# A change to a kernel

A Trainium2 kernel in raw Bass. Each change is traced through the code before it is run; then its result is given, and at the end why.

## The inputs

From the reference program:

~~~python
kernel_name = 'mk_gnn_ffn_d1_gnn_r8_42f988'
_drawn_inputs = setup_inputs
def setup_inputs(seed: int=0):
    np.random.seed(seed)
    _w = jnp.asarray
    def _rec_inputs():
        import jax
        import jax.numpy as jnp
        _gk = jax.random.key(seed)
        x = -0.0006008 + 1.001 * jax.random.normal(jax.random.fold_in(_gk, 1), (6250, 256), jnp.float32)
        src = jax.random.randint(jax.random.fold_in(_gk, 2), (100000,), 0, 6250, jnp.int32)
        dst = jax.random.randint(jax.random.fold_in(_gk, 3), (100000,), 0, 6250, jnp.int32)
        _o = jnp.argsort(dst, stable=True)
        src = src[_o]
        dst = dst[_o]
        return (x, src, dst)
    x, src, dst = _rec_inputs()
    def _L0_gnn_setup():
        import jax, jax.numpy as jnp
        import numpy as np
        N_NODES = 1250
        key = jax.random.key(seed)
        k1, k2, k3, k4 = jax.random.split(key, 4)
        h = jax.random.normal(k1, (N_NODES, 256), dtype=jnp.float32)
        edge_index = jax.random.randint(k2, (2, 40000), 0, N_NODES, dtype=jnp.int64)
        W = jax.random.normal(k3, (256, 512), dtype=jnp.float32) * (1.0 / np.sqrt(512.0))
        b = jax.random.normal(k4, (256,), dtype=jnp.float32) * 0.01
        return {'h': h, 'edge_index': edge_index, 'W': W, 'b': b}
    _L0_gnn_all = _L0_gnn_setup()
    _L0_gnn_in = {k: v for k, v in _L0_gnn_all.items() if k in ('W', 'b')}
    del _L0_gnn_all
    def _L0_ffn_setup():
        import jax, jax.numpy as jnp
        import numpy as np
        E = 8
        K = 2
        D = 256
        H = 512
        DOUT = 256
        EPS = 1e-05
        key = jax.random.key(seed)
        ks = jax.random.split(key, 9)
        s = 0.02
        return {'x': jax.random.normal(ks[0], (4, 1024, D), jnp.float32), 'gamma': 1.0 + 0.05 * jax.random.normal(ks[1], (D,), jnp.float32), 'beta': 0.05 * jax.random.normal(ks[2], (D,), jnp.float32), 'Wr': 0.01 * jax.random.normal(ks[3], (D, E), jnp.float32), 'br': jnp.zeros((E,), jnp.float32), 'W1': s * jax.random.normal(ks[4], (E, D, H), jnp.float32), 'b1': s * jax.random.normal(ks[5], (E, H), jnp.float32), 'W2': s * jax.random.normal(ks[6], (E, H, DOUT), jnp.float32), 'b2': s * jax.random.normal(ks[7], (E, DOUT), jnp.float32)}
    _L0_ffn_all = _L0_ffn_setup()
    _L0_ffn_in = {k: v for k, v in _L0_ffn_all.items() if k in ('gamma', 'beta', 'Wr', 'br', 'W1', 'b1', 'W2', 'b2')}
    del _L0_ffn_all
    return {'x': x, 'src': src, 'dst': dst, 'L0_gnn_W': _L0_gnn_in['W'], 'L0_gnn_b': _L0_gnn_in['b'], 'L0_ffn_gamma': _L0_ffn_in['gamma'], 'L0_ffn_beta': _L0_ffn_in['beta'], 'L0_ffn_Wr': _L0_ffn_in['Wr'], 'L0_ffn_br': _L0_ffn_in['br'], 'L0_ffn_W1': _L0_ffn_in['W1'], 'L0_ffn_b1': _L0_ffn_in['b1'], 'L0_ffn_W2': _L0_ffn_in['W2'], 'L0_ffn_b2': _L0_ffn_in['b2']}
def setup_inputs(seed=0):
    import zlib
    import numpy as np
    out = dict(_drawn_inputs(seed))
    spreads = {'L0_ffn_br': (0.0, 0.1)}
    factors = {'L0_gnn_b': 7.441,
     'L0_ffn_gamma': 7.443,
     'L0_ffn_beta': 6.444,
     'L0_ffn_b1': 8.0,
     'L0_ffn_b2': 5.237}
    for name, (base, spread) in spreads.items():
        noise = np.random.default_rng([zlib.crc32(name.encode()), seed]).standard_normal(out[name].shape)
        drawn = base * np.exp(spread * noise) if base else spread * noise
        out[name] = jnp.asarray(drawn.astype(out[name].dtype))
    for name, factor in factors.items():
        out[name] = (out[name] * factor).astype(out[name].dtype)
    return out
~~~

## The kernel

This version passes the check below. Parts that the changes do not touch are left out, as marked.

~~~python
import concourse.bass as bass
from concourse import mybir
F32 = mybir.dt.float32
BF16 = mybir.dt.bfloat16
I32 = mybir.dt.int32
U32 = mybir.dt.uint32
ALU = mybir.AluOpType
ACT = mybir.ActivationFunctionType
AX_X = mybir.AxisListType.X
ds = bass.ds
P = 128
EPS = 1e-5
class Signal:
    def __init__(self, nc, name):
        self.sem = nc.alloc_semaphore(name)
    def up(self, instruction):
        instruction.then_inc(self.sem, 1)
    def wait(self, engine, item=0):
        if item >= 0:
            engine.wait_ge(self.sem, item + 1)
class Own:
    def __init__(self, nc, name, engine):
        self.sem, self.engine, self.count = nc.alloc_semaphore(name), engine, 0
    def up(self, instruction):
        instruction.then_inc(self.sem, 1)
        self.count += 1
    def settle(self):
        self.engine.wait_ge(self.sem, self.count)
    def then(self, instruction):
        self.up(instruction)
        self.settle()
def build(nc, x, src, dst, gnn_w, gnn_b, gamma, beta, wr, br, w1, b1, w2, b2, out):
    pe, dve, act, pool, sp = nc.tensor, nc.vector, nc.scalar, nc.gpsimd, nc.sync
    N, D = x.shape
    (E,) = src.shape
    X, _, H = w1.shape
    DO = w2.shape[2]
    DC, HC = D // P, H // P
    NT = -(-N // P)
    ET = -(-E // P)
    TAIL = N - (NT - 1) * P
    LB = 7
    NLB = NT // LB
    assert NT == LB * NLB and D == 256 and DO == D and H == 512 and X == 8
    SPR = 17
    STEPS = ET + NT - 1
# ... lines 47 to 58 stand in the diff
    FULL_FS = FIRSTS - (FG - 1) * FS
    assert FS <= P and 0 < FULL_FS <= FS and NT + 1 <= P
    TABLE = ET + 1
    FULL_ROWS, REST = E // P, E % P
    assert FULL_ROWS == ET - 1 and REST
    NOWHERE = 2 * NT * P
    WHOLE = 512 // SPR * SPR
    GW = D + 1
    BANKS = 3
# ... lines 68 to 71 left out
    SIZES = [6, 6, 6, 5, 5, 5, 4, 3, 3, 2, 2, 1, 1]
    BATCHES = [(sum(SIZES[:b]), sum(SIZES[:b + 1])) for b in range(len(SIZES))]
    BM = max(hi - lo for lo, hi in BATCHES)
    NB = len(BATCHES)
# ... lines 76 to 83 left out
    UPTO = [0] + [max(0, -(-(2 * P * hi - SHORT) // P)) for _, hi in BATCHES[:-1]] + [ALL_TILES]
    JB = max(UPTO[b + 1] - UPTO[b] for b in range(NB))
    LISTED = [sum(-(-(UPTO[a + 1] - UPTO[a]) // 4) * 4 for a in range(b)) for b in range(NB + 1)]
# ... lines 87 to 89 left out
    def sb(name, shape, dt=F32):
        return nc.alloc_sbuf_tensor(name, shape, dt)
    def sem(name):
        return nc.alloc_semaphore(name)
    h_rows = nc.dram_tensor("h_rows", (NT * P, D), F32).ap()
    x_rows = nc.dram_tensor("x_rows", (NT * P, D), F32).ap()
    comb = nc.dram_tensor("comb", (TABLE, 2 * P), I32).ap()
    queue = nc.dram_tensor("queue", (QROWS, ROW), F32).ap()
    def at(base, offset, *shape):
        n = 1
        for s in shape:
            n *= s
        v = base[:, offset:offset + n]
        if len(shape) == 2:
            v = v.rearrange("p (a b) -> p a b", a=shape[0])
# ... lines 105 to 118 stand in the diff
    pair_t = sb("pair_t", [P, 2 * D])
    xn_t = sb("xn_t", [P, D])
# ... lines 121 to 134 stand in the diff
    served = sb("served", [P, X + 1])
    small = sb("small", [P, 6, BM])
    u1, sd2, rr, nm, dif, half = (small[:, n, :] for n in range(6))
# ... lines 138 to 143 left out
    place = sb("place", [P, 2, BM])
    place_i = sb("place_i", [P, 2, 2, BM], I32)
# ... lines 146 to 150 left out
    off_i, ew_i = sb("off_i", [P, QT], I32), sb("ew_i", [P, QT], I32)
    wcol = sb("wcol", [P, YB])
    tok_idx = sb("tok_idx", [P, YB, 2], I32)
    out_halves = out.rearrange("n (h d) -> (n h) d", h=2)
    pslot_i = sb("pslot_i", [1, X], I32)
    zcol = sb("zcol", [P, 1])
    padrow = sb("padrow", [P, ROW])
    pcol_i, step_i, qbase_i, e_idx = sb("pcol_i", [P, 1], I32), sb("step_i", [P, GB], I32), sb("qbase_i", [P, X], I32), sb("e_idx", [P, GB], I32)
    bound = sb("bound", [P, 2])
    xall, o = at(region, 0, NT, D)
    hst = [None, None]
# ... lines 162 to 167 stand in the diff
    fst_i, o = at(wflat, 0, FG)
# ... lines 169 to 178 stand in the diff
    tab_i, o = at(eflat, 0, GB, 2 * P)
    tab_f, o = at(eflat, o, GB, 2 * P)
    tab_i = tab_i.bitcast(I32)
    pflat = pay[:, :, :, :].rearrange("p a b c -> p (a b c)")
    wg_sb, o = at(pflat, 0, 2, 2 * D)
    pad_d, o = at(pflat, o, P)
    pad_s, o = at(pflat, o, P)
    rstd, o = at(pflat, o, NT)
    nmr, o = at(pflat, o, NT)
    sd, o = at(pflat, o, NLB, LB)
    mvh, o = at(pflat, o, NLB * LB, 2)
    diag, o = at(pflat, o, NT)
    less, o = at(pflat, o, NT)
    order, o = at(pflat, o, NT)
    counts, o = at(pflat, o, 2)
# ... lines 194 to 199 stand in the diff
    step_col, o = at(pflat, o, GB)
    w128, o = at(pflat, o, GB)
    e_col, o = at(pflat, o, GB)
    pad_d, pad_s = pad_d.bitcast(I32), pad_s.bitcast(I32)
    assert o <= 2 * BM * ROW
    grow, o = at(wflat, 0, RING, GW)
    hot, o = at(wflat, o, SPR, P)
# ... lines 207 to 217 left out
    psum = [nc.alloc_psum_tensor(f"psum{n}", [P, 512], F32) for n in range(8)]
    STEP_BANKS, PAIR, ROUTE, TURN, HID, COUNT = psum[0:3], psum[3], psum[4], psum[5], psum[6], psum[7]
    s_fst, s_dst, s_src, s_pads, s_gw, s_small, s_tail = (sem(n) for n in ("s_fst", "s_dst", "s_src", "s_pads", "s_gw", "s_small", "s_tail"))
    s_x = [sem(f"s_x{b}") for b in range(NLB)]
    s_hst = [sem("s_hst0"), sem("s_hst1")]
    s_tab, s_xrows, s_w1, s_w2 = sem("s_tab"), sem("s_xrows"), sem("s_w1"), sem("s_w2")
    got = [sem(f"got{k}") for k in range(RING)]
    s_own = sem("s_own")
    s_out = [sem(f"s_out{b}") for b in range(NB)]
    s_sent = [sem(f"s_sent{b}") for b in range(NB)]
# ... lines 228 to 235 stand in the diff
    dst_f, src_f, dst_t, src_t, rel_up, srcs_up, ring_ones, acc_zero = (
        Signal(nc, n) for n in ("dst_f", "src_f", "dst_t", "src_t", "rel_up", "srcs_up", "ring_ones", "acc_zero"))
    summed, added, hot_up = Signal(nc, "summed"), Signal(nc, "added"), Signal(nc, "hot_up")
    deg_up, agg_up, pair_up, pair_cp, prod_up, x1_up = (Signal(nc, n) for n in ("deg_up", "agg_up", "pair_up", "pair_cp", "prod_up", "x1_up"))
    var_up, sd_up, rr_up, xn_up = (Signal(nc, n) for n in ("var_up", "sd_up", "rr_up", "xn_up"))
    lt_up, lt_cp, lg_up, dif_up, ex_up, both_up, rank_up, rank_cp, place_up, total_up, list_up = (
        Signal(nc, n) for n in ("lt_up", "lt_cp", "lg_up", "dif_up", "ex_up", "both_up", "rank_up", "rank_cp", "place_up", "total_up", "list_up"))
    beta_up, br_mm, b1_mm, b1_up, b1_t, b1_cp, w1_up, wr_up, padrow_up, zeros_up = (
        Signal(nc, n) for n in ("beta_up", "br_mm", "b1_mm", "b1_up", "b1_t", "b1_cp", "w1_up", "wr_up", "padrow_up", "zeros_up"))
# ... lines 245 to 263 stand in the diff
    LISTS = [t + 7 for t in CHOICE]
    SCATTER = [t + AHEAD if t + AHEAD < STEPS else max(t + 3, STEPS) for t in PLACES]
    begin_at = []
    for b in range(NB):
        t = SCATTER[b] + 2 * size(b) + 7 if SCATTER[b] < STEPS else max(PLACES[b] + 8, STEPS + 5)
        for j in range(UPTO[b], UPTO[b + 1]):
            if begin_at:
                t = max(t, begin_at[-1] + (PACE if begin_at[-1] + PACE < STEPS else 3))
# ... lines 272 to 315 left out
    def sync_head():
        for b in range(NLB):
            if b == 1:
                pads_up.wait(sp)
# ... lines 320 to 323 left out
            t0, t1 = b * LB, min((b + 1) * LB, NT - 1)
            sp.dma_start(xall[:, t0:t1, :], x[t0 * P:t1 * P, :].rearrange("(t p) d -> p t d", p=P)).then_inc(s_x[b], 16)
        tail_up.wait(sp)
        sp.dma_start(xall[0:TAIL, NT - 1, :], x[(NT - 1) * P:N, :]).then_inc(s_tail, 16)
        for b in range(NLB):
# ... lines 329 to 352 stand in the diff
                row = sp.value_load(base_row[0:1, r:r + 1], min_val=0, max_val=(NT - 1) * P)
                sp.dma_start(own[:, 0, :], h_rows[ds(row, P), :]).then_inc(s_own, 16)
                sp.dma_start(own[:, 1, :], x_rows[ds(row, P), :]).then_inc(s_own, 16)
            for r in ends(t - 9):
                x1_up.wait(sp, r)
                row = sp.value_load(base_row[0:1, r:r + 1], min_val=0, max_val=(NT - 1) * P)
                b = next(b for b in range(NB) if r < BATCHES[b][1])
                sp.dma_start(out[ds(row, P), :], acc[:, r, 0:D]).then_inc(s_out[b], 16)
# ... lines 361 to 363 left out
            if t == LISTS[NB - 2] + 2:
# ... lines 365 to 367 left out
                for g in starts:
                    row = sp.snap(g, donate=True, min_val=0, max_val=IDLE - 2 * P)
                    sp.dma_start(queue[ds(row, 2 * P), :].rearrange("(a p) d -> p a d", p=P),
                                 padrow[:, :].unsqueeze(1).broadcast_to([P, 2, ROW])).then_inc(s_pad, 16)
            for j in begins(t + FETCH):
                h, b = j % 2, batch_of(j)
                if j in UPTO:
                    list_up.wait(sp, b)
                    sp.wait_ge(s_sent[b], 16 * 2 * (BATCHES[b][1] - BATCHES[b][0]))
# ... lines 377 to 381 left out
                sp.dma_start(qrow[h], queue[ds(row, P), :]).then_inc(s_row[h], 16)
        landed(sp, ALL_TILES - 1)
        for b, (lo, hi) in enumerate(BATCHES):
            sp.wait_ge(s_out[b], 16 * (hi - lo))
    def scalar_head():
        firsts = dst[P:E:P]
        act.dma_start(fst_i[0:FS, 0:FG - 1], firsts[0:(FG - 1) * FS].rearrange("(g p) -> p g", p=FS), allow_slow_non_contiguous=True).then_inc(s_fst, 16)
        pads_up.wait(act, 1)
        act.dma_start(fst_i[0:FULL_FS, FG - 1:FG], firsts[(FG - 1) * FS:FIRSTS].unsqueeze(1), allow_slow_non_contiguous=True).then_inc(s_fst, 16)
        full = FULL_ROWS * P
        act.dma_start(comb[0:FULL_ROWS, 0:P], dst[0:full].rearrange("(a b) -> a b", b=P)).then_inc(s_dst, 16)
        act.dma_start(comb[0:FULL_ROWS, P:2 * P], src[0:full].rearrange("(a b) -> a b", b=P)).then_inc(s_src, 16)
# ... lines 394 to 404 stand in the diff
            ln_up.wait(act, b)
            if b >= 2:
                act.wait_ge(s_hst[b % 2], 16 * (b // 2))
            for j in range(LB):
# ... lines 409 to 420 stand in the diff
            for r in ends(t - 1):
                deg_up.wait(act, r)
                agg_up.up(act.activation(acc[:, r, 0:D], acc[:, r, 0:D], ACT.Identity, scale=rdeg[:, r:r + 1]))
            for r in ends(t - 4):
# ... lines 425 to 436 stand in the diff
                cols = slice(lo - BATCHES[b][0], hi - BATCHES[b][0])
                var_up.wait(act, g)
                sd_up.up(act.activation(sd2[:, cols], u1[:, cols], ACT.Sqrt))
            for g in closes(t - 12):
                b, lo, hi = GROUPS[g]
# ... lines 442 to 444 left out
                for r in range(lo, hi):
                    n = r - BATCHES[b][0]
                    xn_up.up(act.activation(pay[:, b % 2, n, 0:D], acc[:, r, 0:D], ACT.Identity, bias=nm[:, n:n + 1], scale=rr[:, n:n + 1]))
            for r in logits_at(t):
# ... lines 449 to 455 stand in the diff
                    continue
                dif_up.wait(act, b)
                n = BATCHES[b][1] - BATCHES[b][0]
                ex_up.up(act.activation(half[:, 0:n], dif[:, 0:n], ACT.Tanh, scale=0.5))
            for j in begins(t):
# ... lines 461 to 469 left out
                xt_up.up(act.copy(xt[j % 2], turned(j)[:, 0:D]))
            for j in begins(t - 3):
# ... lines 472 to 474 left out
                for k in range(HC):
                    i = act.activation(gel[j % 2][:, k * P:(k + 1) * P], hidden(j)[:, k * P:(k + 1) * P], ACT.Gelu, bias=b1_col[:, ds(e + k * X, 1)])
                gel_up.up(i)
            for j in results(t - 2):
# ... lines 479 to 488 stand in the diff
        pool.wait_ge(s_pads, 16 * 6)
        for g in range(GB):
            pool.indirect_dma_start(tab_i[0:GS, g, :], None, comb, bass.IndirectOffsetOnAxis(e_idx[0:GS, g:g + 1], 0)).then_inc(s_tab, 16)
    def gpsimd_stream():
        pool.wait_ge(s_hst[0], 16 * ((NLB + 1) // 2))
        pool.wait_ge(s_hst[1], 16 * (NLB // 2))
# ... lines 495 to 504 stand in the diff
                        if n == 0:
                            place_up.wait(pool, b)
                            if b == NB - 1:
                                pool.wait_ge(s_pad, 16 * (X + 1))
                        pool.indirect_dma_start(queue, bass.IndirectOffsetOnAxis(place_i[:, b % 2, n % 2, n // 2:n // 2 + 1], 0),
                                                pay[:, b % 2, n // 2, :], None).then_inc(s_sent[b], 16)
# ... lines 511 to 517 stand in the diff
                if j < WHOLE_ROWS:
                    landed(pool, j - 1)
                    pool.indirect_dma_start(out, bass.IndirectOffsetOnAxis(tok_idx[:, j % YB, 0:1], 0), ysb[j % YB], None,
                                            compute_op=ALU.add).then_inc(s_add, 16)
                else:
                    if j == WHOLE_ROWS:
                        landed(pool, j - 1)
                    for side in range(2):
                        if j > WHOLE_ROWS:
                            pool.wait_ge(s_half[side], 16 * (j - WHOLE_ROWS))
                        pool.indirect_dma_start(out_halves, bass.IndirectOffsetOnAxis(tok_idx[:, j % YB, side:side + 1], 0),
                                                ysb[j % YB][:, side * P:(side + 1) * P], None, compute_op=ALU.add).then_inc(s_half[side], 16)
    def tensor_head():
        consts_up.wait(pe)
        fst_up.wait(pe)
        for side in range(2):
# ... lines 534 to 539 stand in the diff
        ranked.up(pe.matmul(psum[3][0:NT, 0:2], less[0:NT, 0:NT], counts[0:NT, 0:2], start=True, stop=True))
        pe.wait_ge(s_gw, 16)
        for c in range(2 * DC):
            for o_ in range(2):
                i = pe.transpose(psum[4 + c // 2][:, (c % 2) * D + o_ * P:(c % 2) * D + (o_ + 1) * P],
                                 wg_sb[:, o_, c * P:(c + 1) * P], ident[:, :])
# ... lines 546 to 555 stand in the diff
        for g in range(GB):
            dst_f.wait(pe, g)
            i = pe.transpose(psum[4 + g // 4][:, (g % 4) * GS:(g % 4 + 1) * GS], tab_f[0:GS, g, 0:P], ident[0:GS, 0:GS])
            if g in (3, GB - 1):
                dst_t.up(i)
        for g in range(GB):
            src_f.wait(pe, g)
            i = pe.transpose(psum[6 + g // 4][:, (g % 4) * GS:(g % 4 + 1) * GS], tab_f[0:GS, g, P:2 * P], ident[0:GS, 0:GS])
            if g in (3, GB - 1):
# ... lines 565 to 581 stand in the diff
                x1_up.wait(pe, r - 1)
                for c in range(DC):
                    pe.transpose(PAIR[:, c * P:(c + 1) * P], own[:, 0, c * P:(c + 1) * P], ident[:, :])
                for c in range(DC):
                    i = pe.transpose(PAIR[:, D + c * P:D + (c + 1) * P], acc[:, r, c * P:(c + 1) * P], ident[:, :])
                pair_up.up(i)
            for r in ends(t - 6):
# ... lines 589 to 609 stand in the diff
                b1_t.up(i)
            for r in logits_at(t):
# ... lines 612 to 614 left out
                if r == BATCHES[b][0]:
                    rank_cp.wait(pe, b - 1)
                    wr_up.wait(pe)
                for c in range(DC):
                    i = pe.transpose(ROUTE[:, c * P:(c + 1) * P], pay[:, b % 2, r - BATCHES[b][0], c * P:(c + 1) * P], ident[:, :])
# ... lines 620 to 648 left out
            for j in begins(t):
# ... lines 650 to 652 left out
                if begin_at[j] >= STEPS:
                    added.wait(pe, STEPS - 1)
# ... lines 655 to 691 left out
    def vector_head():
# ... lines 693 to 699 left out
        iotas.wait(dve)
        dve.tensor_copy(iota[:, :], iota_i[:, 0:P])
        dve.tensor_copy(step_col[:, :], step_i[:, :])
        d_own.then(dve.tensor_copy(pcol[:, :], pcol_i[:, :]))
        dve.tensor_scalar(bound[:, 0:1], pcol[:, :], float(P), None, ALU.mult)
        dve.tensor_scalar(bound[:, 1:2], pcol[:, :], float(P), float(P), ALU.mult, ALU.add)
        dve.tensor_scalar(tri_b[:, :], iota[:, :], pcol[:, 0:1], None, ALU.is_gt)
        i = dve.tensor_scalar(ident[:, :], iota[:, :], pcol[:, 0:1], None, ALU.is_equal)
        d_own.up(i)
        consts_up.up(dve.memset(zcol[:, :], 0.0))
        dve.tensor_scalar(bounds[:, :], iota[:, 0:NT + 1], float(P), None, ALU.mult)
        dve.wait_ge(s_fst, 32)
# ... lines 712 to 722 stand in the diff
        spread.wait(dve, 1)
# ... lines 724 to 732 stand in the diff
        d_own.then(dve.tensor_scalar(ind_a[0:NT, :], iota_f[0:NT, :], start_rank[0:NT, 0:1], None, ALU.is_ge))
        ind_up.up(dve.scalar_tensor_tensor(ind[0:NT, :], iota_f[0:NT, :], end_col[0:NT, 0:1], ind_a[0:NT, :], ALU.is_lt, ALU.mult))
        tile_stats(2)
        placed.wait(dve, 0)
        placed_cols = psum[6][0:GS, 0:2 * GB].rearrange("p (g c) -> p c g", c=2)
        dve.tensor_copy(w128[0:GS, :], placed_cols[:, 1, :])
        d_own.then(dve.tensor_tensor(e_col[0:GS, :], placed_cols[:, 0, :], step_col[0:GS, :], ALU.add))
        eidx_up.up(dve.tensor_scalar(e_idx[0:GS, :], e_col[0:GS, :], float(ET), None, ALU.min))
        tile_stats(3)
        placed.wait(dve, 1)
        lines = WHOLE // SPR
# ... lines 744 to 749 stand in the diff
        wgt_t.wait(dve)
        for g in range(DC):
            i = dve.tensor_copy(wgt[:, 2 * g:2 * g + 2, :].rearrange("p a b -> p (a b)"), psum[4 + g][:, :])
        wgt_up.up(i)
        tile_stats(5)
        dve.wait_ge(s_tab, 16 * GB)
        for g in range(GB):
            dst_f.up(dve.tensor_scalar(tab_f[0:GS, g, 0:P], tab_i[0:GS, g, 0:P], w128[0:GS, g:g + 1], None, ALU.subtract))
# ... lines 758 to 760 left out
        for part, (lo, hi) in enumerate(((0, 4), (4, GB))):
            dst_t.wait(dve, part)
            i = dve.tensor_copy(rel[:, lo * GS:hi * GS], psum[4 + part][:, 0:(hi - lo) * GS])
        d_own.up(i)
        for part, (lo, hi) in enumerate(((0, 4), (4, GB))):
# ... lines 766 to 771 stand in the diff
        hot_up.up(dve.tensor_tensor(hot[:, k0:k0 + n, :], COUNT[:, 0:P].unsqueeze(1).broadcast_to([P, n, P]),
                                    rel[:, first:first + n].unsqueeze(2).broadcast_to([P, n, P]), ALU.is_equal))
    def route_choice(b):
        lo, hi = BATCHES[b]
        n = hi - lo
        lg_up.wait(dve, hi - 1)
        d_own.then(dve.tensor_tensor(lg[:, 0:n, :], ROUTE[:, D:D + n * X].rearrange("p (a b) -> p a b", a=n),
                                     br_bc[:, :].unsqueeze(1).broadcast_to([P, n, X]), ALU.add))
# ... lines 780 to 793 left out
    def route_places(b):
        lo, hi = BATCHES[b]
        n = hi - lo
        ex_up.wait(dve, b)
        rows = pay[:, b % 2, 0:n, :]
# ... lines 799 to 815 left out
    def tile_list(b):
        n, first, last = UPTO[b + 1] - UPTO[b], LISTED[b], b == NB - 1
# ... lines 818 to 847 left out
    def vector_stream():
# ... lines 849 to 852 left out
        padrow_up.up(dve.tensor_scalar(padrow[:, D:D + 1], pcol[:, :], float(N), None, ALU.add))
# ... lines 854 to 856 left out
        dve.tensor_scalar(trash[:, 1, :], valid[:, :], -1.0, 1.0, ALU.mult, ALU.add)
        d_own.then(dve.tensor_scalar(bound[:, 0:1], pcol[:, :], float(TRASH), None, ALU.add))
        d_own.then(dve.tensor_scalar(trash[:, 0, :], trash[:, 1, :], bound[:, 0:1], None, ALU.mult))
        d_own.then(dve.scalar_tensor_tensor(trash[:, 1, :], trash[:, 1, :], float(P), trash[:, 0, :], ALU.mult, ALU.add))
        acc_zero.wait(dve)
        d_own.then(dve.tensor_copy(COUNT[:, 0:P], iota[:, :]))
# ... lines 863 to 870 stand in the diff
                    dve.load(slot_of, slot_row[0:1, r:r + 1, 0:SPR].rearrange("p a k -> p (a k)"))
                    summed.wait(dve, t - 1)
                    one_hot(HALF, SPR - HALF, t + HALF)
                slot = dve.snap(slot_of[k], donate=True, min_val=0, max_val=NT - 1)
                sums = acc[:, ds(slot, 1), :].rearrange("p a c -> p (a c)")
                summed.wait(dve, t)
                added.wait(dve, t - 1)
                added.up(dve.tensor_tensor(sums, sums, STEP_BANKS[t % BANKS][:, 0:GW], ALU.add))
                if k == HALF - 1 and r + 1 < NT:
                    one_hot(0, HALF, (r + 1) * SPR)
# ... lines 881 to 884 left out
            for r in ends(t - 8):
                prod_up.wait(dve, r)
# ... lines 887 to 891 left out
            for g in closes(t - 9):
                b, lo, hi = GROUPS[g]
# ... lines 894 to 896 left out
            for g in closes(t - 11):
                b, lo, hi = GROUPS[g]
                cols = slice(lo - BATCHES[b][0], hi - BATCHES[b][0])
                sd_up.wait(dve, g)
                xn_up.wait(dve, BATCHES[b][0] - 1)
                d_own.then(dve.reciprocal(rr[:, cols], sd2[:, cols]))
                rr_up.up(dve.scalar_tensor_tensor(nm[:, cols], mv[:, lo:hi, 0], -1.0, rr[:, cols], ALU.mult, ALU.mult))
            if t == 30:
                dve.wait_ge(s_small, 16 * 5)
                d_own.then(dve.memset(beta_at[:, :, :], 0.0))
                for c in range(DC):
                    i = dve.tensor_copy(beta_at[:, c, 0:X * X:X + 1], bet[:, c:c + 1].broadcast_to([P, X]))
                beta_up.up(i)
            if t == 87:
                br_mm.wait(dve)
                dve.tensor_copy(br_bc[:, :], TURN[:, 0:X])
# ... lines 913 to 919 stand in the diff
            for b in range(NB):
                if t == CHOICE[b]:
# ... lines 922 to 957 left out
def kernel(**inputs):
# ... lines 959 to 969 left out
    rows = (-(-n // P) + 1) * P
# ... lines 971 to 974 left out
~~~

## The check

Each version is built for the chip and then run in the instruction-level simulator with its race detector on. The run must end, and the outputs must be finite and agree with the reference within bounds. A version can fail by a data race, a semaphore race, a deadlock, NaN or inf, wrong values, a read of memory that it has not written, or a refusal by the build. The simulator fills memory that was never written with NaN and refuses most reads of bytes that still belong to an earlier tile.

## Change 1, to the kernel above

~~~diff
--- before.py
+++ after.py
@@ -47,12 +47,15 @@
     CELLS = SPR * NT
     assert CELLS - SPR < STEPS <= CELLS
     RING = SPR
-    EARLY = 7
     HALF = 9
     LINE = 20
-    GB = 7
-    GS = CELLS // GB
-    assert GS * GB == CELLS and GS <= P
+    SHARED = NT - 1
+    BOTH = 2 * SHARED
+    TCELLS = CELLS + SHARED
+    GB = 8
+    GS = -(-TCELLS // GB)
+    LAST = GB - 1
+    assert BOTH <= GS <= P and LAST * GS <= CELLS
     FIRSTS = ET - 1
     FG = 7
     FS = -(-FIRSTS // FG)
@@ -105,14 +108,19 @@
         if len(shape) == 3:
             v = v.rearrange("p (a b c) -> p a b c", a=shape[0], b=shape[1])
         return v, offset + n
-    slot_row = sb("slot_row", [1, NT, LINE], I32)
+    singles = sb("singles", [65, NT, LINE], I32)
+    slot_row = singles[0:1, :, :]
+    gb_row = singles[32:33, :, :].rearrange("p r k -> p (r k)").bitcast(F32)[:, 0:D]
+    br_row = singles[64:65, :, :].rearrange("p r k -> p (r k)").bitcast(F32)[:, 0:X]
     region = sb("region", [P, X * DC * H + X * HC * DO])
     acc = sb("acc", [P, NT, GW])
     work = sb("work", [P, RING * GW + SPR * P])
     expert_buf = sb("expert_buf", [P, 2 * (ROW + D + H) + DC * H + YB * DO])
     pay = sb("pay", [P, 2, BM, ROW])
-    rel = sb("rel", [P, CELLS], BF16)
-    srcs = sb("srcs", [P, CELLS], I32)
+    rel = sb("rel", [P, GB * GS], BF16)
+    srcs = sb("srcs", [P, GB * GS], I32)
+    at_row = sb("at_row", [1, -(-BOTH // SPR), LINE], I32)
+    new_b = sb("new_b", [P, 1], BF16)
     b2_bc = sb("b2_bc", [P, X, DO])
     wgt = sb("wgt", [P, 2 * DC, D])
     own = sb("own", [P, 2, D])
@@ -121,14 +129,13 @@
     ident, ones, iota = sb("ident", [P, P]), sb("ones", [P, P]), sb("iota", [P, P])
     tri_b, ones_b = sb("tri_b", [P, P], BF16), sb("ones_b", [P, P], BF16)
     pcol = sb("pcol", [P, 1])
-    gb_row = sb("gb_row", [1, D])
-    base_row = sb("base_row", [1, NT], I32)
+    base_row = slot_row[:, :, SPR]
     tok, valid = sb("tok", [P, NT]), sb("valid", [P, NT])
     trash = sb("trash", [P, 2, NT])
     mv = sb("mv", [P, NT, 2])
     stats = sb("stats", [P, LB, 6])
     rdeg = sb("rdeg", [P, NT])
-    wr_sb, br_row, br_bc = sb("wr_sb", [P, DC, X]), sb("br_row", [1, X]), sb("br_bc", [P, X])
+    wr_sb, br_bc = sb("wr_sb", [P, DC, X]), sb("br_bc", [P, X])
     gam, bet = sb("gam", [P, DC]), sb("bet", [P, DC])
     b1_col = sb("b1_col", [P, HC * X])
     carry, qbase = sb("carry", [P, X]), sb("qbase", [P, X])
@@ -162,6 +169,8 @@
     hst[0], o = at(region, o, LB, D)
     hst[1], o = at(region, o, LB, D)
     assert o <= X * DC * H + X * HC * DO
+    shared, o = at(region, 0, SHARED, GW)
+    assert o <= NT * D
     w1_sb, o = at(region, 0, X, DC, H)
     w2_sb, o = at(region, o, X, HC, DO)
     wflat = work[:, :]
@@ -169,10 +178,14 @@
     fst_f, o = at(wflat, o, FG)
     bounds, o = at(wflat, o, NT + 1)
     under, o = at(wflat, o, FG, NT + 1)
-    iota_i, o = at(wflat, o, CELLS)
-    iota_f, o = at(wflat, o, CELLS)
-    ind_a, o = at(wflat, o, CELLS)
-    ind, o = at(wflat, o, CELLS)
+    iota_i, o = at(wflat, o, GB * GS)
+    iota_f, o = at(wflat, o, GB * GS)
+    ind_a, o = at(wflat, o, GB * GS)
+    ind, o = at(wflat, o, GB * GS)
+    ind_open, o = at(wflat, o, GS)
+    ind_close, o = at(wflat, o, GS)
+    ind_tile, o = at(wflat, o, GS)
+    at_f, o = at(wflat, o, BOTH)
     assert o <= RING * GW + SPR * P
     fst_i, iota_i = fst_i.bitcast(I32), iota_i.bitcast(I32)
     eflat = expert_buf[:, :]
@@ -194,6 +207,15 @@
     lohi, o = at(pflat, o, 2)
     start_rank, o = at(pflat, o, 2)
     coef, o = at(pflat, o, 2)
+    coef_open, o = at(pflat, o, 2)
+    coef_close, o = at(pflat, o, 2)
+    coef_tile, o = at(pflat, o, 2)
+    new, o = at(pflat, o, 1)
+    before, o = at(pflat, o, 2)
+    where, o = at(pflat, o, 3)
+    shared_col, o = at(pflat, o, 1)
+    edge, o = at(pflat, o, 1)
+    low, o = at(pflat, o, 1)
     sort_key, o = at(pflat, o, 1)
     rank48, o = at(pflat, o, 1)
     end_col, o = at(pflat, o, 1)
@@ -228,8 +250,8 @@
     s_pad, s_zero, s_b1 = sem("s_pad"), sem("s_zero"), sem("s_b1")
     s_row = [sem("s_row0"), sem("s_row1")]
     s_add, s_half = sem("s_add"), [sem("s_half0"), sem("s_half1")]
-    iotas, pads_up, tail_up, consts_up, fst_up, diag_up, less_up, ind_up, coef_up = (
-        Signal(nc, n) for n in ("iotas", "pads_up", "tail_up", "consts_up", "fst_up", "diag_up", "less_up", "ind_up", "coef_up"))
+    iotas, pads_up, tail_up, consts_up, fst_up, diag_up, less_up, ind_up, new_up, before_up = (
+        Signal(nc, n) for n in ("iotas", "pads_up", "tail_up", "consts_up", "fst_up", "diag_up", "less_up", "ind_up", "new_up", "before_up"))
     spread, wgt_t, ranked, placed = (Signal(nc, n) for n in ("spread", "wgt_t", "ranked", "placed"))
     eidx_up, rows_up, wgt_up, step_cols = (Signal(nc, n) for n in ("eidx_up", "rows_up", "wgt_up", "step_cols"))
     ln_var, ln_sd, ln_up, h_up = (Signal(nc, n) for n in ("ln_var", "ln_sd", "ln_up", "h_up"))
@@ -245,19 +267,25 @@
     qt_up, xt_up, w1c_up, hid_up, gel_up, y_up, row_up, yb_up, ys_up = (
         Signal(nc, n) for n in ("qt_up", "xt_up", "w1c_up", "hid_up", "gel_up", "y_up", "row_up", "yb_up", "ys_up"))
     d_own, a_own, g_own = Own(nc, "d_own", dve), Own(nc, "a_own", act), Own(nc, "g_own", pool)
+    def upto(n):
+        return BOTH + n * (STEPS - BOTH) // NT
     def ends(t):
-        return [r for r in range(NT) if (r + 1) * STEPS // NT - 1 == t]
+        return [r for r in range(NT) if upto(r + 1) - 1 == t]
+    def gathered(t):
+        return t - SHARED if t >= BOTH else t // 2 if t % 2 == 0 else None
+    def place_of(g):
+        return shared[:, g, :] if g < SHARED else grow[:, (g - SHARED) % RING, :]
     def slot_batch(r):
         return next(b for b in range(NB) if r < BATCHES[b][1])
     GROUPS = [g for b, (lo, hi) in enumerate(BATCHES) for g in ((b, lo, hi - 1), (b, hi - 1, hi)) if g[1] < g[2]]
     def closes(t):
-        return [g for g, (_, _, hi) in enumerate(GROUPS) if hi * STEPS // NT - 1 == t]
+        return [g for g, (_, _, hi) in enumerate(GROUPS) if upto(hi) - 1 == t]
     def logits_at(t):
-        return [r for _, lo, hi in GROUPS for r in range(lo, hi) if hi * STEPS // NT - 1 + 13 + 2 * (r - lo) == t]
+        return [r for _, lo, hi in GROUPS for r in range(lo, hi) if upto(hi) - 1 + 13 + 2 * (r - lo) == t]
     def size(b):
         return BATCHES[b][1] - BATCHES[b][0]
     def after(b, n):
-        return BATCHES[b][1] * STEPS // NT - 1 + n
+        return upto(BATCHES[b][1]) - 1 + n
     CHOICE = [after(b, 16) for b in range(NB)]
     RANKS = [t + 2 for t in CHOICE]
     PLACES = [t + 4 for t in CHOICE]
@@ -329,24 +357,28 @@
             h_up.wait(sp, b)
             sp.dma_start(h_rows[b * LB * P:(b + 1) * LB * P, :].rearrange("(t p) d -> p t d", p=P), hst[b % 2]).then_inc(s_hst[b % 2], 16)
         for b in range(NLB):
-            sp.dma_start(x_rows[b * LB * P:(b + 1) * LB * P, :].rearrange("(t p) d -> p t d", p=P), xall[:, b * LB:(b + 1) * LB, :]).then_inc(s_xrows, 16)
+            rows = slice(b * LB * P, min((b + 1) * LB * P, N))
+            sp.dma_start(x_rows[rows, :], x[rows, :]).then_inc(s_xrows, 16)
     def sync_stream():
         rows_up.wait(sp)
         src_t.wait(sp, 1)
         sp.dma_start(b1_sb, b1).then_inc(s_b1, 16)
         zeros_up.wait(sp)
         sp.dma_start(out[NT * P:NT * P + P, :], xn_t[:, :]).then_inc(s_zero, 16)
+        sp.dma_start(x_rows[N:NT * P, :], xn_t[0:NT * P - N, :]).then_inc(s_zero, 16)
         for t in range(-1, END):
             if t == -1:
                 sp.wait_ge(s_xrows, 16 * NLB)
+                sp.wait_ge(s_zero, 32)
                 sp.wait_ge(s_hst[0], 16 * ((NLB + 1) // 2))
                 sp.wait_ge(s_hst[1], 16 * (NLB // 2))
             for e in range(X):
-                if t == 12 + 6 * e:
+                if t == BOTH + 1 + 5 * e:
+                    summed.wait(sp, BOTH - 1)
                     sp.dma_start(w1_sb[:, e, :, :], w1[e].rearrange("(c p) h -> p c h", p=P)).then_inc(s_w1, 16)
-                if t == 64 + 6 * e:
+                if t == BOTH + 46 + 5 * e:
                     sp.dma_start(w2_sb[:, e, :, :], w2[e].rearrange("(k p) o -> p k o", p=P)).then_inc(s_w2, 16)
-            if t == 114:
+            if t == 30:
                 sp.dma_start(b2_bc[:, :, :], b2.unsqueeze(0).broadcast_to([P, X, DO])).then_inc(s_w2, 16)
             for r in [0] if t == -1 else [q + 1 for q in ends(t - 9) if q + 1 < NT]:
                 x1_up.wait(sp, r - 1)
@@ -394,11 +426,11 @@
         act.dma_start(comb[FULL_ROWS:ET, 0:REST], dst[full:E].unsqueeze(0)).then_inc(s_pads, 16)
         act.dma_start(comb[FULL_ROWS:ET, P:P + REST], src[full:E].unsqueeze(0)).then_inc(s_pads, 16)
         act.dma_start(wg_sb, gnn_w.rearrange("(o p) i -> p o i", p=P)).then_inc(s_gw, 16)
-        act.dma_start(gb_row[:, :], gnn_b.unsqueeze(0)).then_inc(s_small, 16)
+        act.dma_start(gb_row, gnn_b.unsqueeze(0)).then_inc(s_small, 16)
         act.dma_start(gam[:, :], gamma.rearrange("(c p) -> p c", p=P), allow_slow_non_contiguous=True).then_inc(s_small, 16)
         act.dma_start(bet[:, :], beta.rearrange("(c p) -> p c", p=P), allow_slow_non_contiguous=True).then_inc(s_small, 16)
         act.dma_start(wr_sb[:, :, :], wr.rearrange("(c p) e -> p c e", p=P)).then_inc(s_small, 16)
-        act.dma_start(br_row[:, :], br.unsqueeze(0)).then_inc(s_small, 16)
+        act.dma_start(br_row, br.unsqueeze(0)).then_inc(s_small, 16)
         for b in range(NLB):
             ln_var.wait(act, b)
             ln_sd.up(act.activation(sd[:, b, :], sd[:, b, :], ACT.Sqrt))
@@ -409,12 +441,10 @@
                 t = b * LB + j
                 i = act.activation(hst[b % 2][:, j, :], xall[:, t, :], ACT.Identity, bias=nmr[:, t:t + 1], scale=rstd[:, t:t + 1])
             h_up.up(i)
-            if b == NLB - 2:
+            if b == NLB - 3:
                 act.wait_ge(s_tab, 16 * GB)
                 for g in range(GB):
                     src_f.up(act.copy(tab_f[0:GS, g, P:2 * P], tab_i[0:GS, g, P:2 * P]))
-        for lo, hi in ((0, EARLY), (EARLY, NT)):
-            acc_zero.up(act.copy(acc[:, lo:hi, :], zcol[:, 0:1].unsqueeze(1).broadcast_to([P, hi - lo, GW])))
     def scalar_stream():
         expert = {}
         for t in range(END):
@@ -425,12 +455,12 @@
                 pair_up.wait(act, r)
                 prod_up.wait(act, r - 1)
                 pair_cp.up(act.copy(pair_t[:, :], PAIR[:, :]))
-            if t == 105:
+            if t == 168:
                 b1_t.wait(act)
                 b1_cp.up(act.copy(b1_col[:, :], HID[:, 0:HC * X]))
-            if 106 <= t < 106 + 3 * X and t % 3 == 106 % 3:
+            if 169 <= t < 169 + 3 * X and t % 3 == 169 % 3:
                 for c in range(DC):
-                    i = act.activation(w1_sb[:, (t - 106) // 3, c, :], w1_sb[:, (t - 106) // 3, c, :], ACT.Identity, scale=gam[:, c:c + 1])
+                    i = act.activation(w1_sb[:, (t - 169) // 3, c, :], w1_sb[:, (t - 169) // 3, c, :], ACT.Identity, scale=gam[:, c:c + 1])
                 w1_up.up(i)
             for g in closes(t - 10):
                 b, lo, hi = GROUPS[g]
@@ -449,7 +479,7 @@
                 lt_up.wait(act, r)
                 lg_up.wait(act, r - 1)
                 if r == 0:
-                    act.wait_ge(s_zero, 16)
+                    act.wait_ge(s_zero, 32)
                 lt_cp.up(act.copy(xn_t[:, :], ROUTE[:, 0:D]))
             for b in range(NB):
                 if CHOICE[b] + 1 != t:
@@ -479,10 +509,11 @@
                 yb_up.wait(act, j)
                 ys_up.up(act.activation(ysb[j % YB], ysb[j % YB], ACT.Identity, scale=wcol[:, j % YB:j % YB + 1]))
     def gpsimd_head():
-        pool.iota(iota_i, [[1, CELLS]], channel_multiplier=0)
+        pool.iota(iota_i, [[1, GB * GS]], channel_multiplier=0)
         pool.iota(pcol_i[:, :], [[0, 1]], channel_multiplier=1)
         pool.iota(step_i[:, :], [[GS, GB]], channel_multiplier=1)
         iotas.up(pool.iota(qbase_i[:, :], [[QUEUE, X]], channel_multiplier=0))
+        acc_zero.up(pool.memset(acc[:, :, :], 0.0))
         eidx_up.wait(pool)
         pool.wait_ge(s_dst, 16)
         pool.wait_ge(s_src, 16)
@@ -495,10 +526,15 @@
         srcs_up.wait(pool)
         dst_t.wait(pool)
         for t in range(END):
-            if t < STEPS:
-                summed.wait(pool, t - RING)
-                pool.indirect_dma_start(grow[:, t % RING, 0:D], None, h_rows,
-                                        bass.IndirectOffsetOnAxis(srcs[:, t:t + 1], 0)).then_inc(got[t % RING], 16)
+            g = gathered(t) if t < STEPS else None
+            if g is not None:
+                if g >= RING:
+                    pool.wait_ge(got[g % RING], 16 * (g // RING))
+                if g >= SHARED + RING:
+                    summed.wait(pool, t - RING)
+                cell_of = CELLS + g if g < SHARED else t
+                pool.indirect_dma_start(place_of(g)[:, 0:D], None, h_rows,
+                                        bass.IndirectOffsetOnAxis(srcs[:, cell_of:cell_of + 1], 0)).then_inc(got[g % RING], 16)
             for b in range(NB):
                 for n in range(2 * size(b)):
                     if t == SCATTER[b] + n:
@@ -511,7 +547,7 @@
             for j in [i for i in range(ALL_TILES) if SENT_AT[i] == t]:
                 b = batch_of(j)
                 if j in UPTO:
-                    pool.wait_ge(s_zero, 16)
+                    pool.wait_ge(s_zero, 32)
                     for a in range(b + 1):
                         pool.wait_ge(s_out[a], 16 * (BATCHES[a][1] - BATCHES[a][0]))
                 ys_up.wait(pool, j)
@@ -534,6 +570,9 @@
             for g in range(FG):
                 i = pe.matmul(psum[0][0:NT, side:side + 1], under[0:FS, g, side:side + NT], ones[0:FS, 0:1], start=(g == 0), stop=(g == FG - 1))
         spread.up(i)
+        new_up.wait(pe)
+        pe.matmul(psum[7][0:NT, 0:1], tri_b[0:NT, 0:NT], new_b[0:NT, :], start=True, stop=True)
+        before_up.up(pe.matmul(psum[7][0:NT, 1:2], ones_b[0:NT, 0:NT], new_b[0:NT, :], start=True, stop=True))
         diag_up.wait(pe)
         spread.up(pe.matmul(psum[2][0:NT, 0:NT], ones[0:NT, 0:NT], diag[0:NT, 0:NT], start=True, stop=True))
         less_up.wait(pe)
@@ -546,10 +585,21 @@
         wgt_t.up(i)
         ind_up.wait(pe)
         for g in range(GB):
-            i = pe.matmul(psum[6][0:GS, 2 * g:2 * g + 2], ind[0:NT, g * GS:(g + 1) * GS], coef[0:NT, :], start=True, stop=True)
+            cells, part = slice(2 * g, 2 * g + 2), ind[0:NT, g * GS:(g + 1) * GS]
+            i = pe.matmul(psum[6][0:GS, cells], part, coef[0:NT, :], start=True, stop=(0 < g < LAST))
+            if g == 0:
+                pe.matmul(psum[6][0:GS, cells], ind_open[0:NT, :], coef_open[0:NT, :], start=False, stop=False)
+                i = pe.matmul(psum[6][0:GS, cells], ind_close[0:NT, :], coef_close[0:NT, :], start=False, stop=True)
+            if g == LAST:
+                i = pe.matmul(psum[6][0:GS, cells], ind_tile[0:NT, :], coef_tile[0:NT, :], start=False, stop=True)
         placed.up(i)
-        pe.matmul(psum[0][0:1, 0:WHOLE], rank48[0:NT, 0:1], ind[0:NT, 0:WHOLE], start=True, stop=True)
+        pe.matmul(psum[0][0:1, 0:WHOLE], rank48[0:NT, 0:1], ind[0:NT, 0:WHOLE], start=True, stop=False)
+        pe.matmul(psum[0][0:1, 0:GS], rank48[0:NT, 0:1], ind_open[0:NT, :], start=False, stop=False)
+        pe.matmul(psum[0][0:1, 0:GS], rank48[0:NT, 0:1], ind_close[0:NT, :], start=False, stop=True)
         pe.matmul(psum[1][0:1, 0:CELLS - WHOLE], rank48[0:NT, 0:1], ind[0:NT, WHOLE:CELLS], start=True, stop=True)
+        pe.matmul(psum[2][0:1, 0:BOTH], shared_col[0:NT, 0:1], ind[0:NT, 0:BOTH], start=True, stop=False)
+        pe.matmul(psum[2][0:1, 0:BOTH], pcol[0:NT, 0:1], ind_open[0:NT, 0:BOTH], start=False, stop=False)
+        pe.matmul(psum[2][0:1, 0:BOTH], pcol[0:NT, 0:1], ind_close[0:NT, 0:BOTH], start=False, stop=True)
         placed.up(pe.matmul(psum[7][:, 0:NT], coef[0:NT, 1:2].broadcast_to([NT, P]), order[0:NT, 0:NT], start=True, stop=True))
         wgt_up.wait(pe)
         rows_up.wait(pe)
@@ -565,17 +615,27 @@
                 src_t.up(i)
     def tensor_stream():
         expert = {}
+        rows_up.wait(pe)
         ring_ones.wait(pe)
         srcs_up.wait(pe)
         pe.wait_ge(s_small, 16 * 5)
         for t in range(END):
             if t < STEPS:
                 r, k = divmod(t, SPR)
-                pe.wait_ge(got[t % RING], 16 * (t // RING + 1))
+                g = gathered(t)
+                if g is not None:
+                    pe.wait_ge(got[g % RING], 16 * (g // RING + 1))
+                if t < BOTH:
+                    if k == 0:
+                        places = [pe.alloc_register(f"place{r}_{q}") for q in range(min(SPR, BOTH - t))]
+                        pe.load(places, at_row[0:1, r:r + 1, 0:len(places)].rearrange("p a k -> p (a k)"))
+                    rows = shared[:, ds(pe.snap(places[k], donate=True, min_val=0, max_val=SHARED - 1), 1), :].rearrange("p a c -> p (a c)")
+                else:
+                    rows = place_of(g)
                 if k in (0, HALF):
                     hot_up.wait(pe, 2 * r + (k == HALF))
                 added.wait(pe, t - BANKS)
-                summed.up(pe.matmul(STEP_BANKS[t % BANKS][:, 0:GW], hot[:, k, :], grow[:, t % RING, :], start=True, stop=True))
+                summed.up(pe.matmul(STEP_BANKS[t % BANKS][:, 0:GW], hot[:, k, :], rows, start=True, stop=True))
             for r in ends(t - 3):
                 agg_up.wait(pe, r)
                 pe.wait_ge(s_own, 32 * (r + 1))
@@ -589,21 +649,21 @@
                 pair_cp.wait(pe, r)
                 for c in range(2 * DC):
                     pe.matmul(PAIR[:, 0:D], pair_t[:, c * P:(c + 1) * P], wgt[:, c, :], start=(c == 0), stop=False)
-                prod_up.up(pe.matmul(PAIR[:, 0:D], ones[0:1, :], gb_row[0:1, :], start=False, stop=True))
+                prod_up.up(pe.matmul(PAIR[:, 0:D], ones[32:33, :], gb_row, start=False, stop=True))
             if t == 85:
                 beta_up.wait(pe)
                 for c in range(DC):
                     pe.matmul(TURN[:, 0:X], bet[:, c:c + 1].broadcast_to([P, P]), wr_sb[:, c, :], start=(c == 0), stop=False)
-                br_mm.up(pe.matmul(TURN[:, 0:X], ones[0:1, :], br_row[0:1, :], start=False, stop=True))
-            if 87 <= t < 87 + X:
-                e = t - 87
+                br_mm.up(pe.matmul(TURN[:, 0:X], ones[64:65, :], br_row, start=False, stop=True))
+            if 150 <= t < 150 + X:
+                e = t - 150
                 pe.wait_ge(s_w1, 16 * X)
                 for c in range(DC):
                     i = pe.matmul(HID[0:X, :], beta_at[:, c, e * X:(e + 1) * X], w1_sb[:, e, c, :],
                                   start=(e == 0 and c == 0), stop=(e == X - 1 and c == DC - 1))
                 if e == X - 1:
                     b1_mm.up(i)
-            if t == 101:
+            if t == 164:
                 b1_up.wait(pe)
                 for k in range(HC):
                     i = pe.transpose(HID[:, k * X:(k + 1) * X], b1_sb[:, k * P:(k + 1) * P], ident[0:X, 0:X])
@@ -712,11 +772,21 @@
         d_own.then(dve.tensor_copy(fst_f[0:FS, :], fst_i[0:FS, :]))
         fst_up.up(dve.tensor_tensor(under[0:FS, :, :], bounds[0:FS, :].unsqueeze(1).broadcast_to([FS, FG, NT + 1]),
                                     fst_f[0:FS, :].unsqueeze(2).broadcast_to([FS, FG, NT + 1]), ALU.is_gt))
-        dve.tensor_copy(iota_f, iota_i)
+        dve.tensor_copy(iota_f[:, 0:CELLS], iota_i[:, 0:CELLS])
+        dve.tensor_scalar(iota_f[:, CELLS:GB * GS], iota_i[:, CELLS:GB * GS], float(SHARED - CELLS), None, ALU.add)
+        dve.tensor_scalar(edge[:, :], pcol[:, :], float(CELLS - LAST * GS), float(SHARED - CELLS), ALU.is_ge, ALU.mult)
+        dve.memset(shared_col[:, :], float(SHARED))
+        d_own.then(dve.tensor_tensor(step_col[:, LAST:GB], step_col[:, LAST:GB], edge[:, :], ALU.add))
+        dve.tensor_scalar(where[:, 0:1], pcol[:, :], 0.0, None, ALU.is_equal)
+        d_own.up(dve.tensor_scalar(where[:, 1:2], pcol[:, :], float(SHARED), None, ALU.is_equal))
         spread.wait(dve, 0)
         d_own.then(dve.tensor_copy(lohi[0:NT, :], psum[0][0:NT, 0:2]))
-        d_own.then(dve.tensor_tensor(counts[0:NT, 0:1], lohi[0:NT, 1:2], lohi[0:NT, 0:1], ALU.subtract))
-        d_own.then(dve.tensor_scalar(counts[0:NT, 0:1], counts[0:NT, 0:1], 1.0, None, ALU.add))
+        d_own.then(dve.tensor_tensor(low[0:NT, :], lohi[0:NT, 0:1], where[0:NT, 0:1], ALU.subtract))
+        d_own.then(dve.tensor_tensor(new[0:NT, :], lohi[0:NT, 1:2], low[0:NT, :], ALU.is_gt))
+        new_up.up(dve.scalar_tensor_tensor(new_b[0:NT, :], pcol[0:NT, :], float(SHARED), new[0:NT, :], ALU.is_lt, ALU.mult))
+        d_own.then(dve.tensor_tensor(counts[0:NT, 0:1], lohi[0:NT, 1:2], where[0:NT, 1:2], ALU.add))
+        d_own.then(dve.tensor_tensor(counts[0:NT, 0:1], counts[0:NT, 0:1], low[0:NT, :], ALU.subtract))
+        d_own.then(dve.tensor_scalar(counts[0:NT, 0:1], counts[0:NT, 0:1], -1.0, 0.0, ALU.add, ALU.max))
         d_own.then(dve.scalar_tensor_tensor(sort_key[0:NT, :], counts[0:NT, 0:1], 64.0, pcol[0:NT, :], ALU.mult, ALU.add))
         diag_up.up(dve.tensor_scalar(diag[0:NT, 0:NT], ident[0:NT, 0:NT], sort_key[0:NT, 0:1], None, ALU.mult))
         tile_stats(0)
@@ -724,9 +794,25 @@
         less_up.up(dve.tensor_scalar(less[0:NT, 0:NT], psum[2][0:NT, 0:NT], sort_key[0:NT, 0:1], None, ALU.is_gt))
         tile_stats(1)
         ranked.wait(dve)
-        d_own.then(dve.tensor_copy(start_rank[0:NT, :], psum[3][0:NT, 0:2]))
-        dve.tensor_tensor(coef[0:NT, 0:1], lohi[0:NT, 0:1], start_rank[0:NT, 0:1], ALU.subtract)
-        dve.tensor_copy(coef[0:NT, 1:2], bound[0:NT, 0:1])
+        before_up.wait(dve)
+        d_own.then(dve.tensor_copy(before[0:NT, :], psum[7][0:NT, 0:2]))
+        dve.tensor_copy(start_rank[0:NT, 1:2], psum[3][0:NT, 1:2])
+        d_own.then(dve.scalar_tensor_tensor(start_rank[0:NT, 0:1], before[0:NT, 1:2], float(SHARED), psum[3][0:NT, 0:1], ALU.add, ALU.add))
+        for c in (coef, coef_open, coef_close, coef_tile):
+            dve.tensor_copy(c[0:NT, 1:2], bound[0:NT, 0:1])
+        dve.scalar_tensor_tensor(where[0:NT, 0:1], before[0:NT, 0:1], -1.0, pcol[0:NT, :], ALU.add, ALU.add)
+        d_own.then(dve.tensor_tensor(where[0:NT, 2:3], before[0:NT, 0:1], new_b[0:NT, :], ALU.add))
+        dve.scalar_tensor_tensor(where[0:NT, 1:2], where[0:NT, 2:3], -1.0, pcol[0:NT, :], ALU.add, ALU.add)
+        d_own.then(dve.tensor_scalar(where[0:NT, 2:3], where[0:NT, 2:3], float(SHARED - 1), None, ALU.add))
+        dve.tensor_tensor(coef_open[0:NT, 0:1], lohi[0:NT, 0:1], where[0:NT, 0:1], ALU.subtract)
+        dve.tensor_tensor(coef_close[0:NT, 0:1], lohi[0:NT, 1:2], where[0:NT, 1:2], ALU.subtract)
+        dve.tensor_tensor(coef_tile[0:NT, 0:1], lohi[0:NT, 1:2], where[0:NT, 2:3], ALU.subtract)
+        dve.tensor_scalar(ind_open[0:NT, :], iota_f[0:NT, 0:GS], where[0:NT, 0:1], None, ALU.is_equal)
+        dve.scalar_tensor_tensor(ind_close[0:NT, :], iota_f[0:NT, 0:GS], where[0:NT, 1:2], new_b[0:NT, :].broadcast_to([NT, GS]), ALU.is_equal, ALU.mult)
+        first = CELLS - LAST * GS
+        dve.memset(ind_tile[0:NT, 0:first], 0.0)
+        dve.scalar_tensor_tensor(ind_tile[0:NT, first:GS], iota_f[0:NT, CELLS:GB * GS], where[0:NT, 2:3], new_b[0:NT, :].broadcast_to([NT, GS - first]), ALU.is_equal, ALU.mult)
+        dve.scalar_tensor_tensor(coef[0:NT, 0:1], low[0:NT, :], 1.0, start_rank[0:NT, 0:1], ALU.add, ALU.subtract)
         dve.tensor_scalar(rank48[0:NT, :], start_rank[0:NT, 1:2], float(1 - NT), None, ALU.add)
         dve.tensor_scalar(order[0:NT, 0:NT], iota[0:NT, 0:NT], start_rank[0:NT, 1:2], None, ALU.is_equal)
         dve.tensor_tensor(end_col[0:NT, :], start_rank[0:NT, 0:1], counts[0:NT, 0:1], ALU.add)
@@ -744,6 +830,10 @@
         dve.tensor_scalar(slot_row[0:1, 0:lines, 0:SPR], psum[0][0:1, 0:WHOLE].rearrange("p (r k) -> p r k", k=SPR), float(NT - 1), None, ALU.add)
         dve.tensor_scalar(slot_row[0:1, lines:NT, 0:SPR], psum[1][0:1, 0:CELLS - WHOLE].rearrange("p (r k) -> p r k", k=SPR), float(NT - 1), None, ALU.add)
         dve.tensor_copy(base_row[0:1, :], psum[7][0:1, 0:NT])
+        d_own.then(dve.tensor_tensor(at_f[0:1, :], iota_f[0:1, 0:BOTH], psum[2][0:1, 0:BOTH], ALU.subtract))
+        whole = BOTH // SPR
+        dve.tensor_copy(at_row[0:1, 0:whole, 0:SPR], at_f[0:1, 0:whole * SPR].rearrange("p (r k) -> p r k", k=SPR))
+        dve.tensor_copy(at_row[0:1, whole:whole + 1, 0:BOTH - whole * SPR], at_f[0:1, whole * SPR:BOTH].unsqueeze(1))
         d_own.then(dve.tensor_scalar(tok[:, :], psum[7][:, 0:NT], pcol[:, 0:1], None, ALU.add))
         rows_up.up(dve.tensor_scalar(valid[:, :], tok[:, :], float(N), None, ALU.is_lt))
         tile_stats(4)
@@ -766,6 +856,8 @@
             src_t.wait(dve, part)
             i = dve.tensor_copy(srcs[:, lo * GS:hi * GS], psum[6 + part][:, 0:(hi - lo) * GS])
         srcs_up.up(i)
+        h_up.wait(dve, NLB - 1)
+        dve.memset(shared[:, :, D:GW], 1.0)
         ring_ones.up(dve.memset(grow[:, :, D:GW], 1.0))
         d_own.settle()
     def one_hot(k0, n, first):
@@ -863,8 +955,6 @@
         one_hot(0, HALF, 0)
         for t in range(END):
             r, k = divmod(t, SPR)
-            if t == EARLY:
-                acc_zero.wait(dve, 1)
             if t < STEPS:
                 if k == 0:
                     slot_of = [dve.alloc_register(f"slot{r}_{q}") for q in range(SPR)]
@@ -913,7 +1003,7 @@
                 for c in range(DC):
                     i = dve.tensor_scalar(wr_sb[:, c, :], wr_sb[:, c, :], gam[:, c:c + 1], None, ALU.mult)
                 wr_up.up(i)
-            if t == 97:
+            if t == 160:
                 b1_mm.wait(dve)
                 dve.wait_ge(s_b1, 16)
                 b1_up.up(dve.tensor_tensor(b1_sb, b1_sb, HID[0:X, :], ALU.add))
~~~

### Trace

**Step 1. Hunks, in order.**
- Constants: SHARED, BOTH, TCELLS, GB=8, GS. EARLY goes.
- `slot_row`, `gb_row`, `br_row` become partitions 0, 32 and 64 of `singles`; `rel` and `srcs` become GB*GS wide; new `at_row`, `new_b`.
- `base_row` is column 17 of `slot_row`.
- `shared` overlays `xall` in `region`.
- `wflat` gains `ind_open`, `ind_close`, `ind_tile`, `at_f`; `pflat` gains small columns, among them `edge`, `shared_col`, `low`, `where`.
- Signals: `coef_up` out, `new_up` and `before_up` in. `upto`, `gathered`, `place_of` are new.
- SP: `x_rows` comes from `x`; second `s_zero` DMA; weight loads retimed.
- ACT: shifted times, `acc` zeroing removed. Pool: wider iota, `acc` memset, new gather schedule.
- PE: new matmuls on psum 7, 6, 0, 2; register-chosen rows; bias rows at partitions 32 and 64.
- DVE: new head arithmetic, `at_row`, the ones column of `shared`.

**Step 2. Constants.** N=6250 gives NT=49; E=100000 gives ET=782; STEPS=830, CELLS=833. SHARED=48, BOTH=96, TCELLS=881, GS=ceil(881/8)=111, LAST*GS=777. The assert holds: 96<=111<=128 and 777<=833. Four groups of 111 are 444 columns, inside a 512-column bank. `shared` is 48*257=12336, within 12544. `tab_i` and `tab_f` now need 4096 words of `expert_buf`; ROW and YB are defined in left-out lines, so that fit cannot be formed.

**Step 3. Is the step arithmetic right?** With every boundary in its own row, `before[s]=s`. Open step is `before-1+s` = 2s-1; close step is 2s. Tile 0 opens at -1, which matches no cell. Step 0 closes tile 0, step 1 opens tile 1, step 95 opens tile 48. `at_f` is iota minus s: step 0 gives 0, step 1 gives 0, step 94 gives 47, step 95 gives 47. The inner rows number 782-48=734, and 96+734=830. Cell 833+g has `iota_f`=48+g, matching `where[:,2]`=48+s. Values agree.

**Step 4. Prefix sums.** `tri_b[p,i]` is i>p, so its matmul counts new tiles below i; `ones_b` gives the total. Both write psum[7]. The second `start=True` clears bits, not data, as the Trainium skill's PSUM page states, and neither accumulates afterwards. DVE waits `before_up` before reading. The later psum[7] write is behind `ind_up`, which follows that read. `new_b` returns to DVE through `new_up` and `before_up`, so that read is ordered.

**Step 5. New DVE block after `fst_up`, instruction by instruction.**
- `dve.tensor_copy(iota_f[:, 0:CELLS], ...)` and the scalar form for the tail: inputs come from Pool behind `iotas`.
- `dve.tensor_scalar(edge[:, :], pcol[:, :], ...)` writes `edge`, with no increment.
- `dve.memset(shared_col[:, :], float(SHARED))` has no increment.
- `d_own.then(dve.tensor_tensor(step_col[:, LAST:GB], step_col[:, LAST:GB], edge[:, :], ALU.add))` reads `edge`.

Is anything between the write and the read of `edge`? `d_own.then` issues its instruction first and waits afterwards, so this wait follows the read. The last settle ahead is `d_own.then(dve.tensor_copy(fst_f...))`, before `edge` was written. The `under` instruction and the iota copies contain no wait either. The memset touches other bytes and supplies no semaphore. The VectorE page says that program order and DRAIN do not make a same-engine read-after-write safe. It reports that one intervening DVE op hid the stale read on silicon, an observed effect rather than an ordering edge. The access therefore stands unordered, on all partitions.

**Step 6. Does the rest of the block share the gap?** `where[:,0:1]` and `where[:,1:2]` are followed by the `lohi` settle before use. `low`, `new` and each `counts` form are settled one by one. `start_rank[:,1:2]` is covered by the next `then`. `where[:,2:3]` is settled before `where[:,1:2]` reads it, and again before `coef_tile`. `end_col` and `order` precede the settled `ind_a`. `at_f` is settled before both `at_row` copies. Only `edge` lacks its wait between a write and a later read.

**Step 7. `shared` over `xall`.** Pool waits both `s_hst` totals (64 and 48) before gathering; SP issued those DMAs after `h_up`, so ACT has read all of `xall`. DVE waits `h_up` at NLB-1 before the ones column. `x_rows` no longer reads `xall`. The w1 loads begin at t=97 behind `summed.wait(sp, BOTH - 1)`, after the last PE read of `shared`; w2 loads follow on the same queue.

**Step 8. Gather ring.** t=0 gives g=0; t=94 gives g=47; t=96 gives g=48, ring place 0. g=48 to 64 fill places 0 to 16 for the first time. g=65 at t=113 waits `summed` 96, the step that used g=48. The `got` waits precede each reuse: g=17 waits 16 on got[0]. At the end, t=829 gives g=781, and `summed.wait(pool, 812)` precedes it. Ordered.

**Step 9. Other accesses.** `at_row` lines: r=0 loads 17, r=5 loads 11; `rows_up.wait(pe)` precedes them. `ones[32:33]` with `gb_row` at partition 32, and 64 with `br_row`, start on allowed row groups with K=1. The printed waits on `s_zero` all ask for 32. `acc` is zeroed by Pool, and `acc_zero.wait(dve)` covers its first add.

**Step 10. Retimed weights.** PE reaches b1 at 150 to 157 after `s_w1` is complete; DVE adds at 160, PE transposes at 164, ACT copies at 168 and scales from 169 to 190. `upto(6)`=185, so batch 0 chooses at 200, later than all of these. The `s_w2` waits are in left-out lines.

**Step 11. Weighing.** The one fault found is the `edge` read, early in the DVE head and present on every schedule, since no semaphore joins writer and reader. The simulated value may well be right, so wrong numbers rank lower. The unseen `expert_buf` size leaves a small chance of a build refusal. The forecast is that the race detector reports a data race on `edge`.

Verdict before the run: it fails with a data race (chance of passing: 15 in 100).

### Result

The version failed with a data race.

~~~text
RaceCondition: Single-core race (core 0)
READ(pay) without proper synchronization with prior op WRITE(pay) which is DVE instruction #21, but this READ is only synchronized with DVE instructions through #17.
Prior Instruction I-324 : DVE TensorScalarPtr out=[dt.float32@pay_set+1693:[[3120, 128], [1, 1]]] in=[dt.float32@pcol_set:[[1, 128], [1, 1]], 56, -785] op0=AluOpType.is_ge reverse0=False op1=AluOpType.mult reverse1=False apply_transpose=False is_tensor_scalar_addr=False is_scalar_tensor_tensor=False is_tensor_tensor_scan=False negate_second_output=False 
Current Instruction I-326 : DVE TensorTensor out=[dt.float32@pay_set+1705:[[3120, 128], [1, 1]]] in=[dt.float32@pay_set+1705:[[3120, 128], [1, 1]], dt.float32@pay_set+1693:[[3120, 128], [1, 1]]] op=AluOpType.add  update:S[d_own]++1
~~~

## Trying a fix

Step 5 found this fault. WRITE is I-324, DVE #21, `edge` at 1693; READ is I-326, the `step_col` add at 1705. Sync through #17 is the `fst_f` settle, and the `shared_col` memset between supplies no wait. The write of `edge` needs its own settle.

~~~diff
--- before.py
+++ after.py
@@ -775,5 +775,5 @@
         dve.tensor_copy(iota_f[:, 0:CELLS], iota_i[:, 0:CELLS])
         dve.tensor_scalar(iota_f[:, CELLS:GB * GS], iota_i[:, CELLS:GB * GS], float(SHARED - CELLS), None, ALU.add)
-        dve.tensor_scalar(edge[:, :], pcol[:, :], float(CELLS - LAST * GS), float(SHARED - CELLS), ALU.is_ge, ALU.mult)
+        d_own.then(dve.tensor_scalar(edge[:, :], pcol[:, :], float(CELLS - LAST * GS), float(SHARED - CELLS), ALU.is_ge, ALU.mult))
         dve.memset(shared_col[:, :], float(SHARED))
         d_own.then(dve.tensor_tensor(step_col[:, LAST:GB], step_col[:, LAST:GB], edge[:, :], ALU.add))
~~~

The wrapped write increments `d_own`, and DVE waits for that count before the add reads `edge`. Later settles use the running count, so they stay matched, and no space is added. The other new DVE chains already have settles. A second fault may still hide behind this early stop, chiefly in the register-chosen reads of `shared`, the retimed weights or left-out waits. A pass is more likely than not. Chance of passing: 77 in 100.

The patched version passed the check.

The passing run confirms that the wait on the `edge` write removes the reported race and that no second fault showed; the patched version was not run on a chip. The patch cures the fault. "needs its own settle" is too strong: `d_own.then` round that memset, before the add, would also cover the earlier write.

## Why change 1 failed

The deciding rule is the VectorE page's of the Trainium skill: program order and DRAIN do not make a same-engine read-after-write safe. Before the change there was no `edge`, and the copy into `step_col` was settled by `d_own.then(dve.tensor_copy(pcol[:, :], pcol_i[:, :]))`.

Harm on a chip is unclear and not run: the page reports that one intervening DVE op removed the stale read in its measurements, while saying that AWS's compiler treats the dependency as needing a semaphore.

The trace in hindsight. Step 5 decided it, and it holds.

Step 2 left the `expert_buf` fit open on left-out lines; the failing version reached the race detector, so the build did not refuse it. Step 6's "Only `edge` lacks its wait" between a write and a later read is supported by the patched version, which changes that line alone and passed. Steps 9 and 10 rested partly on left-out lines, such as the `s_w2` waits; the run of the patched version raised nothing there.

To carry over. When DVE instructions are added in a raw kernel, check that between each write and a read of it on the same engine there is a wait that covers the write, or an explicit drain. An `Own.then` on the reading instruction waits too late to count.
